# A change to a kernel

A Trainium2 kernel in raw Bass. Each change is traced through the code before it is run; then its result is given, and at the end why.

## The inputs

From the reference program:

~~~python
kernel_name = 'mk_adaln_d1_jaxref_r8_a8bb87'
~~~

The reference program's inputs, by name, type and shape:

~~~text
L0_attn_hidden_states: float32 [8, 512, 128]
L0_attn_in_proj_w: float32 [512, 128]
L0_attn_conv_w: float32 [256, 1, 4]
L0_attn_conv_b: float32 [256]
L0_attn_x_proj_w: float32 [40, 256]
L0_attn_dt_w: float32 [256, 8]
L0_attn_dt_b: float32 [256]
L0_attn_A_log: float32 [256, 16]
L0_attn_D: float32 [256]
L0_attn_out_proj_w: float32 [128, 256]
L0_ffn_router_w: float32 [128, 8]
L0_ffn_router_b: float32 [8]
L0_ffn_sw1: float32 [128, 256]
L0_ffn_sb1: float32 [256]
L0_ffn_sw2: float32 [256, 128]
L0_ffn_sb2: float32 [128]
L0_ffn_rw1: float32 [8, 128, 256]
L0_ffn_rb1: float32 [8, 256]
L0_ffn_rw2: float32 [8, 256, 128]
L0_ffn_rb2: float32 [8, 128]
L0_c: float32 [8, 128]
L0_wmod: float32 [128, 768]
~~~

## The kernel

This version passes the check below. Parts that the changes do not touch are left out, as marked.

~~~python
from contextlib import ExitStack
import concourse.bass as bass
from concourse import mybir
F32 = mybir.dt.float32
F32R = mybir.dt.float32r
ALU = mybir.AluOpType
ACT = mybir.ActivationFunctionType
AX = mybir.AxisListType
B, L, DM = 8, 512, 128
DI = 2 * DM
NS = 16
R = 8
KC = 4
E, H = 8, 256
P = 128
NT = L // P
Q = DI // P
HQ = H // P
NG = 4
NC = NS // NG
CH = NC * Q
M_UP = (E + 1) * HQ
GROUPS = 2
EG = E // GROUPS
DOWNS = GROUPS * NT
UN = 2 * CH
NU = NG // 2
EPS = 1e-5
GATE_MIN = 0.25
STATE_RING = 4
DECAY_RING = 8
AHEAD = 6
BC_RING = 2
MIX_AT = {8: (0,), 9: (1,), 10: (2,), 11: (3, 4), 12: (5,), 13: (6, 7)}
ROW_RB1, ROW_SB1, ROW_CONVB, ROW_DTB, ROW_D, ROWS = 0, 16, 18, 20, 22, 24
SA, CA, GA, SB, CB, GB = range(6)
class Batch:
    def __init__(self, index, parity):
        self.i = index
        self.p = parity
def adaln_mamba_moe_kernel(nc, x, in_proj_w, conv_w, conv_b, x_proj_w, dt_w, dt_b, a_log, d_skip,
                           out_proj_w, router_w, router_b, sw1, sb1, sw2, sb2, rw1, rb1, rw2, rb2,
                           cond, wmod, out):
    bc_dram = nc.dram_tensor("bc_rows", [B, 2 * NS, L], F32).ap()
    with ExitStack() as ctx:
        def sb(name, shape, dtype=F32):
            return ctx.enter_context(nc.sbuf_tensor(name, shape, dtype))
        def sem(name):
            return ctx.enter_context(nc.semaphore(name))
# ... lines 50 to 67 left out
        before = sb("before", [P, E, E], mybir.dt.bfloat16)
# ... lines 69 to 75 left out
        decay = sb("decay", [P, DECAY_RING, NU, L])
# ... lines 77 to 109 left out
        xp_raw = raw[0:2 * NS + R, 2048:2048 + DI]
        dt_raw = raw[:, 2560:2560 + Q * (2 * NS + R)].rearrange("p (q r) -> p q r", q=Q)
        out_raw = raw[:, 3072:3072 + DI]
        vec_raw = raw[0:ROWS, 3584:3584 + P]
        cond_raw = raw[0:B, 3712:3712 + DM]
        condT = raw[:, 3840:3840 + B]
        a_raw = raw[:, 3904:3904 + Q * NS].rearrange("p (q n) -> p q n", q=Q)
        wmod_sb = raw[:, 5120:5120 + 6 * DM]
        up_raw = raw[:, 5888:5888 + (E + 1) * H].rearrange("p (e h) -> p e h", e=E + 1)
        psum = ctx.enter_context(nc.psum_tensor("psum", [P, 8, 512], F32))
        Y = (psum[:, 0, :], psum[:, 1, :])
        IN = psum[:, 2:4, :]
        A = (psum[:, 4, :], psum[:, 5, :])
        OUTP = psum[:, 6, :]
        G_ROWS = psum[:, 6:8, :].rearrange("p a c -> p (a c)")
        MISC = psum[:, 7, :]
        MOD = psum[:, 6, 0:6 * B]
        cond_in = sem("condition_in")
        vec_in = sem("vectors_in")
        taps_in = sem("convolution_in")
        proj_in = sem("projections_in")
        experts_in = sem("experts_in")
        x_in = sem("x_in")
        x1_in = sem("residual_in")
        bc_stored = sem("bc_stored")
        b_in = [sem(f"b_in{i}") for i in range(BC_RING)]
        c_in = [sem(f"c_in{i}") for i in range(BC_RING)]
        out_stored = sem("out_stored")
        const_made = sem("const_made")
        raw_ready = sem("conv_scaled")
        set_mm = sem("setup_matmul")
        set_ev = sem("setup_evacuated")
        cond_silu = sem("cond_silu")
        gate_steps = sem("gate_steps")
        a_exp = sem("a_exp")
        bn_done = sem("bn_done")
        stats_done = sem("stats_done")
        rstd_eps = sem("rstd_eps")
        rstd_done = sem("rstd_done")
        xhat_done = sem("xhat_done")
        xT_done = sem("xT_done")
        h_done = sem("h_done")
        conv_done = sem("conv_done")
        xb_done = sem("xb_done")
        z_done = sem("z_done")
        zs_done = sem("zs_done")
        xproj_done = sem("xproj_done")
        bcdt_done = sem("bcdt_done")
        dt_done = sem("dt_done")
        sp_abs = sem("softplus_abs")
        sp_relu = sem("softplus_relu")
        delta_step = sem("delta_steps")
        sp_exp = sem("softplus_exp")
        sp_ln = sem("softplus_ln")
        delta_done = sem("delta_done")
        skip_done = sem("skip_done")
        du_done = sem("du_done")
        decay_done = sem("decay_done")
        input_done = sem("input_done")
        scan_done = sem("scan_done")
        read_done = sem("readout_done")
        yacc_done = sem("yacc_done")
        skip_acc = sem("skip_accumulated")
        gT_done = sem("gT_done")
        g_tr = sem("g_transposed")
        g_done = sem("g_done")
        oproj_done = sem("oproj_done")
        att_done = sem("attention_rows_done")
        attT_done = sem("attention_transposed")
        x1_done = sem("x1_done")
        bn2_done = sem("bn2_done")
        stats2_done = sem("stats2_done")
        rstd2_eps = sem("rstd2_eps")
        rstd2_done = sem("rstd2_done")
        xhat2_done = sem("xhat2_done")
        x1T_done = sem("x1T_done")
        h2_done = sem("h2_done")
        h2_high = sem("h2_high")
        h2_split = sem("h2_split")
        up_high = sem("up_high")
        up_split = sem("up_split")
        router_mm = sem("router_matmul")
        lg_step = sem("router_logits_steps")
        router_exp = sem("router_exp")
        prob_step = sem("router_prob_steps")
        w9_done = sem("weights_done")
        w9T_mm = sem("weights_transposed")
        w9T_done = sem("weightsT_done")
        up_done = sem("up_done")
        gelu_done = sem("gelu_done")
        down_done = sem("down_done")
        shared_done = sem("shared_done")
        mixmul_done = sem("mixmul_done")
        mixT_done = sem("mix_accumulated")
        acc_done = sem("expert_rows_done")
        accT_done = sem("experts_transposed")
        out_done = sem("out_done")
        silu_table = sem("silu_table_loaded")
        exp_table = sem("exp_table_loaded")
        gelu_table = sem("gelu_table_loaded")
        block = ctx.enter_context(nc.Block())
        def units_after(b, u):
            return b.i * UN + (u + 1)
        def unit(u):
            return u // (2 * Q), (u // 2) % Q, NU * (u % 2)
        CONSTS = 8
        EXPERT_LOADS = 8 * 16
        MM_COND, MM_MOD, MM_TAPS, MM_PROJ, MM_VEC = range(1, 6)
        EV_MOD, EV_TAPS, EV_PROJ, EV_VEC = range(1, 5)
        def mixed_after(a, j):
            return mixmul_done, DOWNS * a.i + j + 1
        UP_RING = (A[0], A[1], OUTP)
        def is_last(b):
            return isinstance(b.i, int) and b.i == B - 1
        def residual_tile(b):
            return x_sb[:, :, :] if is_last(b) else x1[:, :, :]
        def pipeline(eng, slots, setup=None):
            slots(None, None, None, Batch(0, 0))
            if setup:
                setup()
            slots(None, None, Batch(0, 0), Batch(1, 1))
            for i in range(B + 1):
                slots(*(Batch(k, k % 2) if 0 <= k < B else None for k in (i, i - 1, i + 1, i + 2)))
        @block.sync
        def _(sp):
# ... lines 235 to 259 left out
            def load_bc(b, pair):
                slot = pair % BC_RING
                for which, arrived in enumerate((b_in[slot], c_in[slot])):
                    if not (isinstance(b.i, int) and b.i * NC + pair < BC_RING):
                        sp.wait_ge(read_done if which else input_done,
                                   units_after(b, 2 * Q * (pair - BC_RING) + 2 * Q - 1))
                    src = bc_dram[b.i, which * NS + pair * NG:which * NS + (pair + 1) * NG, :]
                    sp.dma_start(bc[:, slot, which, :, :].rearrange("p n t -> p (n t)"),
                                 src.rearrange("n t -> (n t)").partition_broadcast(P)
                                 ).then_inc(arrived, 16)
            def load_x(m):
                sp.dma_start(x_sb[:, :, :], x[m.i].rearrange("(t p) d -> p t d", p=P)
                             ).then_inc(x_in, 16)
            def load_residual(b):
                sp.dma_start(residual_tile(b), x[b.i].rearrange("(t p) d -> p t d", p=P)
                             ).then_inc(x1_in, 16)
# ... lines 276 to 305 left out
        def _(pool):
# ... lines 307 to 319 left out
            def make_rstd(which, stats, eps_added, done, b):
                pool.wait_ge(stats, b.i + 1)
                pool.tensor_tensor(rstd[:, which, :], mean_var[:, which, :, 1], eps_tile,
                                   ALU.add).then_inc(eps_added, 1)
                pool.wait_ge(eps_added, b.i + 1)
                pool.tensor_tensor(rstd[:, which, :], rstd[:, which, :], minus_half,
                                   ALU.pow).then_inc(done, 1)
            def readout(b, u, paced=True):
                pair, q, first = unit(u)
                if u % (2 * Q) == 0:
                    pool.wait_ge(c_in[pair % BC_RING], b.i * 32 + 16 * (pair // BC_RING + 1))
                if paced:
                    pool.wait_ge(input_done, units_after(b, u + 1))
                pool.wait_ge(scan_done, units_after(b, u))
                pool.tensor_tensor(state[:, u % STATE_RING, :, :], state[:, u % STATE_RING, :, :],
                                   bc[:, pair % BC_RING, 1, first:first + NU, :],
                                   ALU.mult).then_inc(read_done, 1)
            def slots(b, a, n, m):
                if a:
                    readout(a, UN - 1, paced=b is not None)
                for u in range(UN - 1):
                    if b:
                        readout(b, u)
                    if a and u == 2:
                        make_rstd(1, stats2_done, rstd2_eps, rstd2_done, a)
                    if m and u == 5:
                        make_rstd(0, stats_done, rstd_eps, rstd_done, m)
            pipeline(pool, slots)
        @block.tensor
        def _(pe):
# ... lines 350 to 378 left out
            def y_start(b):
                if not (isinstance(b.i, int) and b.i == 0):
                    pe.wait_ge(gT_done, b.i)
                pe.wait_ge(skip_done, Q * b.i + Q)
                for q in range(Q):
                    for t in range(NT):
                        last = nc.tensor.matmul(Y[q][:, t * P:(t + 1) * P],
                                                skip[:, q, t * P:(t + 1) * P], ident[:, :],
                                                start=(t == 0), stop=False, is_transpose=True,
                                                skip_group_check=True)
                last.then_inc(skip_acc, 1)
            def y_add(b, u):
                _, q, _ = unit(u)
                pe.wait_ge(read_done, units_after(b, u))
                for s in range(NU):
                    for t in range(NT):
                        last = nc.tensor.matmul(Y[q][:, t * P:(t + 1) * P],
                                                state[:, u % STATE_RING, s, t * P:(t + 1) * P],
                                                ident[:, :], start=False,
                                                stop=(u in (UN - 3, UN - 1) and s == NU - 1),
                                                is_transpose=True, skip_group_check=True)
                last.then_inc(yacc_done, 1)
            def x_transpose(m, n, a):
                pe.wait_ge(xhat_done, m.i + 1)
                if a:
                    pe.wait_ge(w9T_done, a.i + 1)
                elif n:
                    pe.wait_ge(bcdt_done, n.i + 1)
                for t in range(NT):
                    last = nc.tensor.transpose(MISC[:, t * P:(t + 1) * P], x_sb[:, t, :], ident[:, :])
                last.then_inc(xT_done, 1)
            def conv_in(n, q):
                if q == 0:
                    if isinstance(n.i, int) and n.i == 0:
                        pe.wait_ge(set_ev, EV_TAPS)
                    pe.wait_ge(h_done, n.i + 1)
                    if not (isinstance(n.i, int) and n.i < 3):
                        pe.wait_ge(mixmul_done, DOWNS * (n.i - 2))
                    elif n.i > 0:
                        pe.wait_ge(zs_done, 2 * n.i)
                for k in range(KC):
                    last = nc.tensor.matmul(A[q], conv_in_wT[:, q, k, :], h_sb[:, k:k + L],
                                            start=(k == 0), stop=(k == KC - 1))
                last.then_inc(conv_done, 1)
            def z_proj(n, half):
                pe.wait_ge(sp_abs, Q * n.i + half + 1)
                for t in range(2):
                    rows_of = KC - 1 + (2 * half + t) * P
                    last = nc.tensor.matmul(A[half][:, t * DI:(t + 1) * DI],
                                            h_sb[:, rows_of:rows_of + P],
                                            z_wT[:, :], start=True, stop=True)
                last.then_inc(z_done, 1)
            def x_proj(n):
                if isinstance(n.i, int) and n.i == 0:
                    pe.wait_ge(set_ev, EV_PROJ)
                pe.wait_ge(xb_done, Q * n.i + Q)
                for q in range(Q):
                    last = nc.tensor.matmul(MISC[0:2 * NS + R, :], xp_wT[:, q, :], du[:, n.p, q, :],
                                            start=(q == 0), stop=(q == Q - 1))
                last.then_inc(xproj_done, 1)
            def dt_proj(n, q):
                pe.wait_ge(bcdt_done, n.i + 1)
                nc.tensor.matmul(A[q], dt_wT[2 * NS:2 * NS + R, q, :],
                                 bcdt[2 * NS:2 * NS + R, :], start=True,
                                 stop=True).then_inc(dt_done, 1)
            def g_transpose(a, n):
                pe.wait_ge(gT_done, a.i + 1)
                if not (isinstance(a.i, int) and a.i == 0):
                    pe.wait_ge(out_done, a.i)
                if n:
                    pe.wait_ge(bcdt_done, n.i + 1)
                else:
                    pe.wait_ge(w9T_done, a.i)
                for q in range(Q):
                    for t in range(NT):
                        last = nc.tensor.transpose(G_ROWS[:, q * L + t * P:q * L + (t + 1) * P],
                                                   gT[:, t, q * P:(q + 1) * P], ident[:, :])
                last.then_inc(g_tr, 1)
            def out_proj(a):
                pe.wait_ge(g_done, a.i + 1)
                for q in range(Q):
                    last = nc.tensor.matmul(OUTP, out_wT[:, q, :], g_soft[:, q, :],
                                            start=(q == 0), stop=(q == Q - 1))
                last.then_inc(oproj_done, 1)
            def att_transpose(a):
                pe.wait_ge(att_done, a.i + 1)
                for t in range(NT):
                    last = nc.tensor.transpose(OUTP[:, t * DM:(t + 1) * DM],
                                               turned[:, t * P:(t + 1) * P], ident[:, :])
                last.then_inc(attT_done, 1)
            def keep_busy(a, n, count):
                if n:
                    pe.wait_ge(zs_done, 2 * n.i + 2)
                else:
                    pe.wait_ge(mixmul_done, DOWNS * a.i)
                for k in range(count):
                    nc.tensor.transpose(A[1][:, 0:P], ident[:, :], ident[:, :])
            def x1_transpose(a):
                pe.wait_ge(xhat2_done, a.i + 1)
                for t in range(NT):
                    last = nc.tensor.transpose(MISC[:, t * P:(t + 1) * P], xhat2[:, t, :], ident[:, :])
                last.then_inc(x1T_done, 1)
            def router(a):
                if isinstance(a.i, int) and a.i == 0:
                    pe.wait_ge(experts_in, EXPERT_LOADS)
                pe.wait_ge(h2_high, a.i + 1)
                for t in range(NT):
                    last = nc.tensor.matmul(MISC[:, t * E:(t + 1) * E], h2[:, t * P:(t + 1) * P],
                                            router_sb[:, :], start=True, stop=True)
                last.then_inc(router_mm, 1)
# ... lines 489 to 499 left out
                    pe.wait_ge(zs_done, 2 * n.i + m + 1)
                else:
                    pe.wait_ge(mixmul_done, DOWNS * a.i)
                cols = slice((m % HQ) * P, (m % HQ + 1) * P)
                high, low = up_hi[:, m // HQ, cols], up_lo[:, m // HQ, cols]
                nc.tensor.matmul(bank, high, h2_hi[:, :], start=True, stop=False)
                nc.tensor.matmul(bank, high, h2_lo[:, :], start=False, stop=False)
                nc.tensor.matmul(bank, low, h2_hi[:, :], start=False,
                                 stop=True).then_inc(up_done, 1)
            def weights_transpose(a):
                pe.wait_ge(w9_done, a.i + 1)
                pe.wait_ge(lg_step, 3 * a.i + 1)
                for t in range(NT):
                    last = nc.tensor.transpose(MISC[0:E + 1, t * P:(t + 1) * P], w9[:, t, :],
                                               ident[:, :])
                last.then_inc(w9T_mm, 1)
            def shared_down(a):
                pe.wait_ge(gelu_done, M_UP * a.i + M_UP)
                pe.wait_ge(w9T_done, a.i + 1)
                for q in range(HQ):
                    nc.tensor.matmul(OUTP, down_w[:, E, q, :], h1[:, E * HQ + q, :],
                                     start=(q == 0), stop=False, skip_group_check=True)
                nc.tensor.matmul(OUTP, down_bias[:, :], w9T[:, :], start=False, stop=False,
                                 skip_group_check=True).then_inc(shared_done, 1)
            def down(a, j):
                group, t = j // NT, j % NT
                ts = slice(t * P, (t + 1) * P)
                if j < 2:
                    pe.wait_ge(gelu_done, M_UP * a.i + M_UP - 2 + j)
                else:
                    pe.wait_ge(*mixed_after(a, j - 2))
                for e in range(EG):
                    for q in range(HQ):
                        last = nc.tensor.matmul(A[j % 2][:, e * DM:(e + 1) * DM],
                                                h1[:, (group * EG + e) * HQ + q, ts],
                                                down_w[:, group * EG + e, q, :],
                                                start=(q == 0), stop=(q == HQ - 1))
                last.then_inc(down_done, 1)
            def mix_add(a, j):
                t = j % NT
                pe.wait_ge(*mixed_after(a, j))
                for e in range(EG):
                    last = nc.tensor.matmul(OUTP[:, t * P:(t + 1) * P], mix[:, j % 2, e, :],
                                            ident[:, :], start=False,
                                            stop=(j == DOWNS - 1 and e == EG - 1),
                                            is_transpose=True, skip_group_check=True)
                last.then_inc(mixT_done, 1)
            def acc_transpose(a):
                pe.wait_ge(acc_done, a.i + 1)
                for t in range(NT):
                    last = nc.tensor.transpose(OUTP[:, t * DM:(t + 1) * DM],
                                               turned[:, t * P:(t + 1) * P], ident[:, :])
                last.then_inc(accT_done, 1)
            def slots(b, a, n, m):
                if n:
                    conv_in(n, 0)
                if a:
                    y_add(a, UN - 3)
                if n:
                    conv_in(n, 1)
                if a:
                    y_add(a, UN - 2)
                    y_add(a, UN - 1)
                if n:
                    x_proj(n)
                if a:
                    g_transpose(a, n)
                if b:
                    y_start(b)
                if a:
                    out_proj(a)
                if n:
                    dt_proj(n, 0)
                if a:
                    att_transpose(a)
                if n:
                    dt_proj(n, 1)
                if b:
                    y_add(b, 0)
                if n:
                    z_proj(n, 0)
                    z_proj(n, 1)
                if b:
                    y_add(b, 1)
                if a:
                    keep_busy(a, n, 14)
                    x1_transpose(a)
                    keep_busy(a, n, 12)
                    router(a)
                for k in range(M_UP):
                    if a:
                        up(a, n, k)
                    if b and k in (2, 8, 14):
                        y_add(b, 2 + (k - 2) // 6)
                if a:
                    weights_transpose(a)
                    shared_down(a)
                    down(a, 0)
                if b:
                    y_add(b, 5)
                if a:
                    down(a, 1)
                if b:
                    y_add(b, 6)
                for u in range(8, UN - 2):
                    for j in MIX_AT[u]:
                        if a and j + 2 < DOWNS:
                            down(a, j + 2)
                        if a:
                            mix_add(a, j)
                    if m and u == 10:
                        x_transpose(m, n, a)
                    if b:
                        y_add(b, u - 1)
                if a:
                    acc_transpose(a)
            pipeline(pe, slots, setup)
        @block.scalar
        def _(act):
            loads = [
                (cond_in, cond_raw, cond),
                (cond_in, wmod_sb, wmod),
                (vec_in, vec_raw[ROW_RB1:ROW_SB1, :], rb1.rearrange("e (q p) -> (e q) p", p=P)),
                (vec_in, vec_raw[ROW_SB1:ROW_CONVB, :], sb1.rearrange("(q p) -> q p", p=P)),
                (vec_in, vec_raw[ROW_CONVB:ROW_DTB, :], conv_b.rearrange("(q p) -> q p", p=P)),
                (vec_in, vec_raw[ROW_DTB:ROW_D, :], dt_b.rearrange("(q p) -> q p", p=P)),
                (vec_in, vec_raw[ROW_D:ROWS, :], d_skip.rearrange("(q p) -> q p", p=P)),
                (vec_in, a_raw, a_log.rearrange("(q p) n -> p q n", p=P)),
            ]
            for arrived, dst, src in loads:
                act.dma_start(dst, src).then_inc(arrived, 16)
            act.wait_ge(set_mm, MM_COND)
            nc.scalar.activation(condT, psum[:, 2, 0:B], ACT.Silu).then_inc(cond_silu, 1)
            def setup():
                act.wait_ge(vec_in, 6 * 16)
                nc.scalar.activation(a_neg[:, :, :], a_raw, ACT.Exp).then_inc(a_exp, 1)
            def load_silu_table(n):
                if not (isinstance(n.i, int) and n.i == 0):
                    act.wait_ge(silu_table, n.i)
                nc.scalar.activation(table_scratch[:, 0:1], eps_tile[:, 0:1],
                                     ACT.Silu).then_inc(silu_table, 1)
            def load_gelu_table(a):
                if not (isinstance(a.i, int) and a.i == 0):
                    act.wait_ge(gelu_table, a.i)
                nc.scalar.activation(table_scratch[:, 2:3], eps_tile[:, 0:1],
                                     ACT.Gelu).then_inc(gelu_table, 1)
            def load_exp_table(a):
                if not (isinstance(a.i, int) and a.i == 0):
                    act.wait_ge(exp_table, a.i)
                nc.scalar.activation(table_scratch[:, 1:2], eps_tile[:, 0:1],
                                     ACT.Exp).then_inc(exp_table, 1)
            def decays(b, u):
                pair, q, first = unit(u)
                r = u % DECAY_RING
                if u == 0:
                    act.wait_ge(delta_done, Q * b.i + Q)
                if not (isinstance(b.i, int) and b.i == 0 and u < DECAY_RING):
                    act.wait_ge(scan_done, units_after(b, u - DECAY_RING))
                for s in range(NU):
                    k = pair * NG + first + s
                    last = nc.scalar.activation(decay[:, r, s, 1:L], delta[:, b.p, q, 1:L], ACT.Exp,
                                                scale=a_neg[:, q, k:k + 1])
                last.then_inc(decay_done, 1)
            def h_rows(n):
                act.wait_ge(xT_done, n.i + 1)
                if not (isinstance(n.i, int) and n.i == 0):
                    act.wait_ge(z_done, 2 * n.i)
                else:
                    act.wait_ge(set_ev, EV_MOD)
                nc.scalar.activation(h_sb[:, KC - 1:KC - 1 + L], MISC, ACT.Identity,
                                     scale=modT[:, 1, bass.ds(n.i, 1)],
                                     bias=modT[:, 0, bass.ds(n.i, 1)]).then_inc(h_done, 1)
            def x_silu(n, q):
                if q == 0 and not (isinstance(n.i, int) and n.i < 2):
                    act.wait_ge(input_done, (n.i - 1) * UN)
                if q == 0 and n.i == 0:
                    act.wait_ge(set_ev, EV_VEC)
                act.wait_ge(conv_done, Q * n.i + q + 1)
                nc.scalar.activation(du[:, n.p, q, :], A[q], ACT.Silu,
                                     bias=vec[:, ROW_CONVB + q:ROW_CONVB + q + 1]
                                     ).then_inc(xb_done, 1)
            def skip_term(n):
                act.wait_ge(delta_done, Q * n.i + Q)
                for q in range(Q):
                    act.wait_ge(xb_done, Q * n.i + q + 1)
                    nc.scalar.activation(skip[:, q, :], du[:, n.p, q, :], ACT.Identity,
                                         scale=vec[:, ROW_D + q:ROW_D + q + 1]).then_inc(skip_done, 1)
            def z_gate(n):
                if not (isinstance(n.i, int) and n.i < 2):
                    act.wait_ge(gT_done, n.i - 1)
                zs = z_silu[:, n.p, :, :].rearrange("p t c -> p (t c)")
                for j in range(2):
                    act.wait_ge(z_done, 2 * n.i + j + 1)
                    nc.scalar.activation(zs[:, j * 512:(j + 1) * 512], A[j],
                                         ACT.Silu).then_inc(zs_done, 1)
            def bcdt_rows(n):
                act.wait_ge(xproj_done, n.i + 1)
                if not (isinstance(n.i, int) and n.i == 0):
                    act.wait_ge(bc_stored, n.i * 16)
                    act.wait_ge(dt_done, Q * n.i)
                nc.scalar.activation(bcdt[:, :], MISC[0:2 * NS + R, :], ACT.Copy).then_inc(bcdt_done, 1)
            def softplus_relu(n, q):
                act.wait_ge(dt_done, Q * n.i + q + 1)
                nc.scalar.activation(delta[:, n.p, q, :], A[q], ACT.Relu,
                                     bias=vec[:, ROW_DTB + q:ROW_DTB + q + 1]).then_inc(sp_relu, 1)
            def softplus_abs(n, q, b):
                if b:
                    act.wait_ge(skip_acc, b.i + 1)
                act.wait_ge(dt_done, Q * n.i + q + 1)
                nc.scalar.activation(skip[:, q, :], A[q], ACT.Abs,
                                     bias=vec[:, ROW_DTB + q:ROW_DTB + q + 1]).then_inc(sp_abs, 1)
            def softplus_exp(n, a):
                act.wait_ge(sp_abs, Q * n.i + Q)
                if a:
                    act.wait_ge(oproj_done, a.i + 1)
                elif n.i > 0:
                    act.wait_ge(delta_done, Q * n.i)
                nc.scalar.activation(g_soft[:, :, :], skip[:, :, :], ACT.Exp,
                                     scale=-1.0).then_inc(sp_exp, 1)
            def softplus_log(n):
                act.wait_ge(sp_exp, n.i + 1)
                nc.scalar.activation(skip[:, :, :], g_soft[:, :, :], ACT.Ln,
                                     bias=1.0).then_inc(sp_ln, 1)
            def g_rows(a, n):
                act.wait_ge(g_tr, a.i + 1)
                act.wait_ge(delta_done, Q * a.i + 2 * Q if n or isinstance(a.i, int) and a.i < B - 1
                            else Q * B)
                nc.scalar.activation(g_soft[:, :, :].rearrange("p q t -> p (q t)"), G_ROWS,
                                     ACT.Copy).then_inc(g_done, 1)
            def att_rows(a):
                act.wait_ge(oproj_done, a.i + 1)
                nc.scalar.activation(turned[:, :], OUTP, ACT.Copy,
                                     scale=gateT[:, 0, bass.ds(a.i, 1)]).then_inc(att_done, 1)
            def mix_scaled(a, j):
                group, t = j // NT, j % NT
                if j == 0:
                    act.wait_ge(w9_done, a.i + 1)
                act.wait_ge(down_done, DOWNS * a.i + j + 1)
                if j >= 2:
                    act.wait_ge(mixT_done, DOWNS * a.i + j - 1)
                for e in range(EG):
                    last = nc.scalar.activation(mix[:, j % 2, e, :],
                                                A[j % 2][:, e * DM:(e + 1) * DM], ACT.Copy,
                                                scale=w9[:, t, group * EG + e:group * EG + e + 1])
                last.then_inc(mixmul_done, 1)
            def acc_rows(a):
                act.wait_ge(mixT_done, DOWNS * a.i + DOWNS)
                nc.scalar.activation(turned[:, :], OUTP, ACT.Copy,
                                     scale=gateT[:, 1, bass.ds(a.i, 1)]).then_inc(acc_done, 1)
            def h2_rows(a):
                act.wait_ge(x1T_done, a.i + 1)
                nc.scalar.activation(h2[:, :], MISC, ACT.Identity, scale=modT[:, 3, bass.ds(a.i, 1)],
                                     bias=modT[:, 2, bass.ds(a.i, 1)]).then_inc(h2_done, 1)
                nc.scalar.activation(h2_hi[:, :], MISC, ACT.Identity,
                                     scale=modT[:, 3, bass.ds(a.i, 1)],
                                     bias=modT[:, 2, bass.ds(a.i, 1)]).then_inc(h2_high, 1)
            def router_e(a):
                act.wait_ge(lg_step, 3 * a.i + 3)
                nc.scalar.activation(ex[:, :, :], lg[:, :, :], ACT.Exp).then_inc(router_exp, 1)
            def weights_out(a):
                act.wait_ge(w9T_mm, a.i + 1)
                if not (isinstance(a.i, int) and a.i == 0):
                    act.wait_ge(shared_done, a.i)
                nc.scalar.activation(w9T[:, :], MISC[0:E + 1, :], ACT.Copy).then_inc(w9T_done, 1)
            def gelu(a, m):
                act.wait_ge(up_done, M_UP * a.i + m + 1)
                if m == 0 and not (isinstance(a.i, int) and a.i == 0):
                    act.wait_ge(down_done, DOWNS * a.i)
                bias = ROW_RB1 + m
                nc.scalar.activation(h1[:, m, :], UP_RING[m % 3], ACT.Gelu,
                                     bias=vec[:, bias:bias + 1]).then_inc(gelu_done, 1)
            def slots(b, a, n, m):
                if n:
                    load_silu_table(n)
                    x_silu(n, 0)
                    x_silu(n, 1)
                    bcdt_rows(n)
                if a:
                    g_rows(a, n)
                    att_rows(a)
                for q in range(Q):
                    if n:
                        softplus_relu(n, q)
                        softplus_abs(n, q, b)
                if n and n.i > 0:
                    z_gate(n)
                if n:
                    softplus_exp(n, a)
                if a:
                    load_exp_table(a)
                    h2_rows(a)
                if b:
                    decays(b, AHEAD)
                    decays(b, AHEAD + 1)
                if a:
                    router_e(a)
                    load_gelu_table(a)
                    for k in range(M_UP):
                        gelu(a, k)
                    weights_out(a)
                if n:
                    softplus_log(n)
                if b:
                    decays(b, AHEAD + 2)
                for j in range(DOWNS - 1):
                    if b:
                        decays(b, AHEAD + 3 + j)
                    if n and j in (4, 5):
                        decays(n, j - 4)
                    if m and j == 6:
                        h_rows(m)
                    if a:
                        mix_scaled(a, j)
                if n:
                    decays(n, 2)
                if a:
                    mix_scaled(a, DOWNS - 1)
                    acc_rows(a)
                if n:
                    skip_term(n)
                    for u in range(3, AHEAD):
                        decays(n, u)
                    if n.i == 0:
                        z_gate(n)
            pipeline(act, slots, setup)
        @block.vector
        def _(dve):
            nc.vector.memset(h_sb[:, 0:KC - 1], 0.0)
            nc.vector.memset(decay[:, :, :, 0:1], 0.0)
            def setup():
                dve.wait_ge(taps_in, 2 * 16)
                for q in range(Q):
                    for k in range(KC):
                        last = nc.vector.tensor_scalar(conv_in_raw[:, q, k, :], in_raw[:, q, :],
                                                       conv_raw[:, q, k:k + 1], None, ALU.mult)
                last.then_inc(raw_ready, 1)
                dve.wait_ge(set_mm, MM_MOD)
                for j in range(4):
                    last = nc.vector.tensor_scalar(modT[:, j, :], MOD[:, j * B:(j + 1) * B],
                                                   float(j % 2), None, ALU.add)
                last.then_inc(set_ev, 1)
                raw_gates = MOD[:, 4 * B:6 * B].rearrange("p (g b) -> p g b", g=2)
                nc.vector.tensor_scalar(gate_sign[:, :, :], raw_gates, 0.0, 2.0, ALU.is_ge,
                                        ALU.mult).then_inc(gate_steps, 1)
                nc.vector.tensor_scalar(gateT[:, :, :], raw_gates, -1.0, GATE_MIN, ALU.mult,
                                        ALU.max).then_inc(gate_steps, 1)
                dve.wait_ge(gate_steps, 2)
                nc.vector.tensor_tensor(gateT[:, :, :], gateT[:, :, :], raw_gates,
                                        ALU.max).then_inc(gate_steps, 1)
                dve.wait_ge(gate_steps, 3)
                nc.vector.scalar_tensor_tensor(out=gateT[:, :, :], in0=gate_sign[:, :, :],
                                               scalar=-1.0, in1=gateT[:, :, :], op0=ALU.add,
                                               op1=ALU.mult).then_inc(gate_steps, 1)
                dve.wait_ge(set_mm, MM_TAPS)
                for q in range(Q):
                    last = nc.vector.tensor_copy(
                        conv_in_wT[:, q, :, :].rearrange("p k c -> p (k c)"), psum[:, 4 + q, :])
                last.then_inc(set_ev, 1)
                dve.wait_ge(set_mm, MM_PROJ)
                nc.vector.tensor_copy(z_wT[:, :], psum[:, 0, 0:DI])
                nc.vector.tensor_copy(out_wT[:, :, :].rearrange("p q d -> p (q d)"),
                                      psum[:, 0, DI:2 * DI])
                nc.vector.tensor_copy(small_w[0:2 * NS + R, :], psum[0:2 * NS + R, 1, 0:DI])
                for q in range(Q):
                    last = nc.vector.tensor_copy(xp_wT[:, q, :],
                                                 psum[:, 1, DI + q * 64:DI + q * 64 + 2 * NS + R])
                last.then_inc(set_ev, 1)
                dve.wait_ge(set_mm, MM_VEC)
                nc.vector.tensor_copy(vec[:, :], psum[:, 3, 0:ROWS]).then_inc(set_ev, 1)
                dve.wait_ge(a_exp, 1)
                nc.vector.tensor_scalar(a_neg[:, :, :], a_neg[:, :, :], -1.0, None, ALU.mult)
            def stats(n):
                dve.wait_ge(x_in, 16 * n.i + 16)
                for t in range(NT):
                    last = nc.vector.bn_stats(bn[:, t, :], x_sb[:, t, :])
                last.then_inc(bn_done, 1)
                dve.wait_ge(bn_done, n.i + 1)
                nc.vector.memset(pace, 0.0)
                for t in range(NT):
                    last = nc.vector.bn_aggr(mean_var[:, 0, t, :], bn[:, t, :])
                last.then_inc(stats_done, 1)
            def xhat(n):
                dve.wait_ge(rstd_done, n.i + 1)
                for t in range(NT):
                    last = nc.vector.tensor_scalar(x_sb[:, t, :], x_sb[:, t, :],
                                                   mean_var[:, 0, t, 0:1], rstd[:, 0, t:t + 1],
                                                   ALU.subtract, ALU.mult)
                last.then_inc(xhat_done, 1)
            def make_delta(n):
                e = g_soft[:, :, :]
                d = delta[:, n.p, :, :]
                dve.wait_ge(sp_relu, Q * n.i + Q)
                dve.wait_ge(sp_exp, n.i + 1)
                nc.vector.tensor_tensor(d, d, e, ALU.add).then_inc(delta_step, 1)
                dve.wait_ge(delta_step, 3 * n.i + 1)
                dve.wait_ge(sp_ln, n.i + 1)
                nc.vector.tensor_scalar(e, e, 1.0, 1.0, ALU.add,
                                        ALU.subtract).then_inc(delta_step, 1)
                dve.wait_ge(delta_step, 3 * n.i + 2)
                nc.vector.tensor_tensor(d, d, e, ALU.subtract).then_inc(delta_step, 1)
                dve.wait_ge(delta_step, 3 * n.i + 3)
                for q in range(Q):
                    nc.vector.tensor_tensor(delta[:, n.p, q, :], delta[:, n.p, q, :],
                                            skip[:, q, :], ALU.add).then_inc(delta_done, 1)
            def delta_x(n):
                dve.wait_ge(delta_done, Q * n.i + Q)
                dve.wait_ge(xproj_done, n.i + 1)
                dve.wait_ge(skip_done, Q * n.i + Q)
                nc.vector.tensor_tensor(du[:, n.p, :, :], du[:, n.p, :, :], delta[:, n.p, :, :],
                                        ALU.mult).then_inc(du_done, 1)
            def scan_input(b, u):
                pair, q, first = unit(u)
                if u == 0:
                    dve.wait_ge(du_done, b.i + 1)
                if u % (2 * Q) == 0:
                    dve.wait_ge(b_in[pair % BC_RING], b.i * 32 + 16 * (pair // BC_RING + 1))
                if not (isinstance(b.i, int) and b.i == 0 and u == 0):
                    dve.wait_ge(scan_done, units_after(b, u - 1))
                nc.vector.tensor_tensor(IN, bc[:, pair % BC_RING, 0, first:first + NU, :],
                                        du[:, b.p, q:q + 1, :].broadcast_to([P, NU, L]),
                                        ALU.mult).then_inc(input_done, 1)
            def scan(b, u):
                dve.wait_ge(decay_done, units_after(b, u))
                if not (isinstance(b.i, int) and b.i == 0 and u < STATE_RING):
                    dve.wait_ge(yacc_done, units_after(b, u - STATE_RING))
                dve.wait_ge(input_done, units_after(b, u))
                nc.vector.tensor_tensor_scan(
                    state[:, u % STATE_RING, :, :].rearrange("p n t -> p (n t)"),
                    decay[:, u % DECAY_RING, :, :].rearrange("p n t -> p (n t)"),
                    IN.rearrange("p n t -> p (n t)"), 0.0, ALU.mult, ALU.add).then_inc(scan_done, 1)
            def gate_y(a):
                dve.wait_ge(yacc_done, units_after(a, UN - 1))
                dve.wait_ge(zs_done, 2 * a.i + 2)
                if not (isinstance(a.i, int) and a.i == 0):
                    dve.wait_ge(mixT_done, DOWNS * a.i)
                nc.vector.tensor_tensor(
                    gT.rearrange("p t (q c) -> p q t c", q=Q),
                    psum[:, 0:2, :].rearrange("p q (t c) -> p q t c", t=NT),
                    z_silu[:, a.p, :, :].rearrange("p t (q c) -> p q t c", q=Q),
                    ALU.mult).then_inc(gT_done, 1)
            def residual(a):
                x1_tile = residual_tile(a)
                dve.wait_ge(x1_in, 16 * a.i + 16)
                dve.wait_ge(attT_done, a.i + 1)
                nc.vector.tensor_tensor(x1_tile, OUTP.rearrange("p (t d) -> p t d", t=NT), x1_tile,
                                        ALU.add).then_inc(x1_done, 1)
                dve.wait_ge(x1_done, a.i + 1)
                for t in range(NT):
                    last = nc.vector.bn_stats(bn[:, t, :], x1_tile[:, t, :])
                last.then_inc(bn2_done, 1)
                dve.wait_ge(bn2_done, a.i + 1)
                nc.vector.memset(pace, 0.0)
                for t in range(NT):
                    last = nc.vector.bn_aggr(mean_var[:, 1, t, :], bn[:, t, :])
                last.then_inc(stats2_done, 1)
            def x1hat(a):
                x1_tile = residual_tile(a)
                dve.wait_ge(rstd2_done, a.i + 1)
                if not (isinstance(a.i, int) and a.i == 0):
                    dve.wait_ge(out_stored, 16 * a.i)
                for t in range(NT):
                    last = nc.vector.tensor_scalar(xhat2[:, t, :], x1_tile[:, t, :],
                                                   mean_var[:, 1, t, 0:1], rstd[:, 1, t:t + 1],
                                                   ALU.subtract, ALU.mult)
                last.then_inc(xhat2_done, 1)
            def logits(a):
                if isinstance(a.i, int) and a.i == 0:
                    dve.wait_ge(experts_in, EXPERT_LOADS)
                dve.wait_ge(router_mm, a.i + 1)
                dve.wait_ge(g_tr, a.i + 1)
                nc.vector.tensor_tensor(lg[:, :, :], MISC[:, 0:NT * E].rearrange("p (t e) -> p t e", t=NT),
                                        router_bias[:, :].unsqueeze(1).broadcast_to([P, NT, E]),
                                        ALU.add).then_inc(lg_step, 1)
                dve.wait_ge(lg_step, 3 * a.i + 1)
                nc.vector.tensor_reduce(rmax, lg[:, :, :], AX.X, ALU.max).then_inc(lg_step, 1)
                dve.wait_ge(lg_step, 3 * a.i + 2)
                nc.vector.tensor_tensor(lg[:, :, :], lg[:, :, :],
                                        rmax.unsqueeze(2).broadcast_to([P, NT, E]),
                                        ALU.subtract).then_inc(lg_step, 1)
            def top2(a):
# ... lines 980 to 990 left out
                other = pr[:, :, :].unsqueeze(2).broadcast_to([P, NT, E, E])
                nc.vector.tensor_tensor(gt_eq[:, 1, :, :, :], other, mine, ALU.is_equal
                                        ).then_inc(prob_step, 1)
                nc.vector.tensor_tensor(gt_eq[:, 0, :, :, :], other, mine, ALU.is_gt
                                        ).then_inc(prob_step, 1)
                dve.wait_ge(prob_step, k + 5)
                nc.vector.tensor_tensor(
                    gt_eq[:, 1, :, :, :], gt_eq[:, 1, :, :, :],
                    before[:, :, :].unsqueeze(1).broadcast_to([P, NT, E, E]),
                    ALU.mult).then_inc(prob_step, 1)
                dve.wait_ge(prob_step, k + 6)
                nc.vector.tensor_tensor(gt_eq[:, 0, :, :, :], gt_eq[:, 0, :, :, :],
                                        gt_eq[:, 1, :, :, :], ALU.add).then_inc(prob_step, 1)
                dve.wait_ge(prob_step, k + 7)
                nc.vector.tensor_reduce(rank[:, :, :], gt_eq[:, 0, :, :, :], AX.X,
                                        ALU.add).then_inc(prob_step, 1)
                dve.wait_ge(prob_step, k + 8)
                nc.vector.scalar_tensor_tensor(out=w9[:, :, 0:E], in0=rank[:, :, :], scalar=1.5,
                                               in1=pr[:, :, :], op0=ALU.is_lt,
                                               op1=ALU.mult).then_inc(w9_done, 1)
            def split_up_weights():
                dve.wait_ge(experts_in, EXPERT_LOADS)
                nc.vector.tensor_copy(up_hi[:, :, :], up_raw).then_inc(up_high, 1)
                dve.wait_ge(up_high, 1)
                nc.vector.tensor_tensor(up_lo[:, :, :], up_raw, up_hi[:, :, :].bitcast(F32),
                                        ALU.subtract).then_inc(up_split, 1)
            def split_h2(a):
                dve.wait_ge(h2_high, a.i + 1)
                if not (isinstance(a.i, int) and a.i == 0):
                    dve.wait_ge(up_done, M_UP * a.i)
                nc.vector.tensor_tensor(h2_lo[:, :], h2[:, :], h2_hi[:, :].bitcast(F32),
                                        ALU.subtract).then_inc(h2_split, 1)
            def finish(a):
                dve.wait_ge(accT_done, a.i + 1)
                nc.vector.tensor_tensor(out_sb[:, :, :], OUTP.rearrange("p (t d) -> p t d", t=NT),
                                        residual_tile(a), ALU.add).then_inc(out_done, 1)
            def slots(b, a, n, m):
                if b:
                    scan_input(b, 0)
                    scan(b, 0)
                    scan_input(b, 1)
                if a:
                    gate_y(a)
                if b:
                    scan(b, 1)
                    scan_input(b, 2)
                    scan(b, 2)
                if b:
                    scan_input(b, 3)
                if a:
                    residual(a)
                if b:
                    scan(b, 3)
                if a:
                    x1hat(a)
                if b:
                    scan_input(b, 4)
                if a:
                    split_h2(a)
                    logits(a)
                if b:
                    scan(b, 4)
                    scan_input(b, 5)
                    scan(b, 5)
                if a:
                    top2(a)
                if b:
                    scan_input(b, 6)
                if m:
                    stats(m)
                if b:
                    scan(b, 6)
                if m:
                    xhat(m)
                if n and n.i == 0:
                    split_up_weights()
                if b:
                    scan_input(b, 7)
                    scan(b, 7)
                if n:
                    make_delta(n)
                for u in range(8, UN):
                    if b:
                        scan_input(b, u)
                    if a:
                        if u == UN - 1:
                            finish(a)
                    if b:
                        scan(b, u)
                    if n and u == 12:
                        delta_x(n)
            pipeline(dve, slots, setup)
_INS = ["L0_attn_hidden_states", "L0_attn_in_proj_w", "L0_attn_conv_w", "L0_attn_conv_b",
        "L0_attn_x_proj_w", "L0_attn_dt_w", "L0_attn_dt_b", "L0_attn_A_log", "L0_attn_D",
        "L0_attn_out_proj_w", "L0_ffn_router_w", "L0_ffn_router_b", "L0_ffn_sw1", "L0_ffn_sb1",
        "L0_ffn_sw2", "L0_ffn_sb2", "L0_ffn_rw1", "L0_ffn_rb1", "L0_ffn_rw2", "L0_ffn_rb2",
        "L0_c", "L0_wmod"]
_OUTS = [((B, L, DM), "float32")]
def kernel(**inputs):
    import numpy as _np
    import concourse.bacc as _bacc
    from concourse import mybir as _mybir
    from concourse.bass_utils import run_bass_kernel_spmd as _run
    nc = _bacc.Bacc("TRN2", target_bir_lowering=False, num_devices=1)
    arrays, args = {}, []
    for name in _INS:
        a = _np.ascontiguousarray(inputs[name])
        arrays[f"in_{name}_dram"] = a
        args.append(nc.dram_tensor(f"in_{name}_dram", a.shape, _mybir.dt.from_np(a.dtype),
                                   kind="ExternalInput").ap())
    for i, (shape, dtype) in enumerate(_OUTS):
        dt = _mybir.dt.from_np(_np.dtype(dtype))
        args.append(nc.dram_tensor(f"out_{i}_dram", shape, dt, kind="ExternalOutput").ap())
    adaln_mamba_moe_kernel(nc, *args)
    r = _run(nc, [arrays], core_ids=[0])
    return r.results[0]["out_0_dram"]
~~~

## The check

Each version is built for the chip and then run in the instruction-level simulator with its race detector on. The run must end, and the outputs must be finite and agree with the reference within bounds. A version can fail by a data race, a semaphore race, a deadlock, NaN or inf, wrong values, a read of memory that it has not written, or a refusal by the build. The simulator fills memory that was never written with NaN and refuses most reads of bytes that still belong to an earlier tile. The race detector takes semaphore waits and drains, with what follows from them, as order. Queue order serves between TensorE's matmuls and transposes, except in the row-tile case below; on another engine it does not order a compute instruction's write after an earlier compute instruction's read, whatever the distance. It also counts as data races, when nothing orders them, two engines on one PSUM bank and 32-partition quadrant, reads included; two matmuls from different row tiles of one tiling mode into one bank and quadrant; and two Pool instructions in which different Q7 cores both read or both write the same 16 partitions, the cores being counted from each operand's start partition. A wait on an engine's compute instruction covers its earlier compute instructions. Most reads of SBUF or PSUM bytes last written under another tensor's name are refused, padding included.

## Change 1, to the kernel above

~~~diff
--- before.py
+++ after.py
@@ -554,14 +554,16 @@
                 if n:
                     conv_in(n, 0)
                 if a:
+                    y_add(a, UN - 4)
+                if n:
+                    conv_in(n, 1)
+                if a:
                     y_add(a, UN - 3)
-                if n:
-                    conv_in(n, 1)
-                if a:
                     y_add(a, UN - 2)
+                if n:
+                    x_proj(n)
+                if a:
                     y_add(a, UN - 1)
-                if n:
-                    x_proj(n)
                 if a:
                     g_transpose(a, n)
                 if b:
@@ -609,7 +611,7 @@
                             mix_add(a, j)
                     if m and u == 10:
                         x_transpose(m, n, a)
-                    if b:
+                    if b and u < UN - 3:
                         y_add(b, u - 1)
                 if a:
                     acc_transpose(a)
@@ -804,6 +806,8 @@
                 for j in range(DOWNS - 1):
                     if b:
                         decays(b, AHEAD + 3 + j)
+                    if n and j == 3:
+                        skip_term(n)
                     if n and j in (4, 5):
                         decays(n, j - 4)
                     if m and j == 6:
@@ -816,7 +820,6 @@
                     mix_scaled(a, DOWNS - 1)
                     acc_rows(a)
                 if n:
-                    skip_term(n)
                     for u in range(3, AHEAD):
                         decays(n, u)
                     if n.i == 0:
@@ -1045,11 +1048,11 @@
                     x1hat(a)
                 if b:
                     scan_input(b, 4)
+                    scan(b, 4)
                 if a:
                     split_h2(a)
                     logits(a)
                 if b:
-                    scan(b, 4)
                     scan_input(b, 5)
                     scan(b, 5)
                 if a:
~~~

### Trace

1. The hunks.
   - PE, slot start: unit 12 (`UN - 4`) of batch a is added after `conv_in(n, 0)`, units 13 and 14 after `conv_in(n, 1)`, and unit 15 after `x_proj(n)`. Touched: Y banks 0-1, A banks 4-5, MISC bank 7, `yacc_done`.
   - PE loop: `y_add(b, u - 1)` only for u < 13.
   - ACT: `skip_term(n)` moves from after the mix loop to j == 3. Touched: `skip`, `du`, `skip_done`.
   - DVE: `scan(b, 4)` moves ahead of `split_h2` and `logits`. Touched: state slot 0, IN banks 2-3, `scan_done`.

2. Is each unit added once and in order? UN = 16. Units 0-6 are explicit. The loop runs u = 8..13, and the guard keeps u = 8..12, giving units 7..11. The next slot adds 12, 13, 14, 15 before `y_start(b)`. `yacc_done` still rises 1..16 in unit order. For batch 7, slot i = 8 has a = 7 and b, n None, so the four adds run there. The `stop` units 13 (q = 0) and 15 (q = 1) remain the last of each bank.

3. Does the later unit 12 starve a scan? Within slot b, `scan(b, 15)` needs unit 11, count 16b+12, which is issued at u = 12. In the next slot `scan(b, 0)` waits for `units_after(b, -4)`, the old unit 12. PE reaches it after `conv_in(n, 0)`, whose waits are `h_done` (previous slot, j == 6) and `mixmul_done` 8(n.i-2), or `zs_done` for n.i = 1, 2. All come from ACT's previous slot. The tail of that slot includes `decays(n, 5)`, which needs old unit 13 scanned, hence yacc of unit 9. No cycle.

4. Is state slot 0 overwritten early? `scan(b, 0)` waits for count 16b-3, exactly units 0..12 of the old batch. Slots 1-3 match units 13-15 likewise.

5. Unit 15 now follows `x_proj(n)`. Could that close a cycle? `x_proj` waits for `xb_done`. `x_silu(n)` waits for `conv_done` of both halves and for `input_done` (n.i-1)*16, all inputs of a, issued a slot ago. PE has issued both `conv_in` calls. Units 13 and 14 need readouts from the previous slot; the readout of 14 is paced on input 15. Readout of 15 is paced on `scan_input(b, 0)`, which waits only for `scan_done` of a and the du and B loads. Closed.

6. `xproj_done` no longer implies unit 15 was added. Who relied on it? `bcdt_rows` has its own waits on `bc_stored` and `dt_done`. MISC's last reader, `h_rows(n)`, is covered by `h_done`. `softplus_relu(n, q)` overwrites `delta[n.p]`, last read by `decays(a, 15)`; it waits for `dt_done`, and `dt_proj` still follows `y_add(a, UN - 1)`, whose wait reaches back through read, scan and `decay_done`. Matmuls complete in program order according to the Trainium skill (TensorE page), so the chain holds.

7. Bank ownership: `x_proj` writes bank 7, the adds banks 0-1. `gate_y(a)` still waits for all 16 adds, and `y_start(b)` waits for `gT_done`. No second engine enters.

8. `skip_term(n)` at j == 3: could it block ACT forever? It waits for `delta_done` 2n+2. `make_delta` follows `scan(b, 7)`, needing decay 7, yacc of unit 3 and top2. Inputs `sp_relu`, `sp_exp`, `sp_ln`, `router_exp` and the gelus all precede it on ACT. PE's y_add 3 sits at k = 8 among the ups. Nothing needs `mix_scaled` 3 or decay 13. ACT would wait for the same count one trip later in `decays(n, 0)`.

9. Is `skip` still read when overwritten? DVE's read finishes at `delta_done`. ACT's own Ln write and Exp read are closed through `sp_ln` and `sp_exp` into `make_delta`. PE's `y_start(b)` read closed at `skip_acc` before `softplus_abs`. The du read precedes `delta_x`, which waits for `skip_done`. With n.i = 0, b is None and PE has not read `skip`.

10. `scan(b, 4)` earlier: it needs decay 4 (previous slot), input 4 just issued, and `yacc_done` 16b+1. PE's `y_add(b, 0)` stands behind g_transpose, out_proj, att_transpose and dt_proj. Their DVE input is `gate_y(a)`, issued before. Neither `split_h2` nor `logits` is needed. `scan_input(b, 5)` still waits for `scan_done`, protecting IN. `logits` keeps `router_mm` and `g_tr`.

11. Parts of sync and setup, and of `up` and `top2`, are left out; all counter totals are unchanged.

12. The riskiest new access is the scan writing state slot 0 while unit 12 is postponed across the slot; `dve.wait_ge(yacc_done, units_after(b, u - STATE_RING))` closes it. For `skip`, the `delta_done` wait closes it. No fault was found, so a pass is forecast.

Verdict before the run: it passes the check (chance of passing: 93 in 100).

### Result

The version failed with a data race.

~~~text
RaceCondition: Single-core race (core 0)
READ(decay) without proper synchronization with prior op WRITE(decay) which is Activation instruction #71, but this READ is only synchronized with Activation instructions through #70.
Prior Instruction I-4425 : ACT Activation wait:S[scan_done]>=7 out=[dt.float32@decay_set+6145:[[8192, 128], [1, 511]]] in=[dt.float32@delta_set+513:[[2048, 128], [1, 511]], 0, dt.float32@a_neg_set+28:[[32, 128], [1, 1]], 0] func=ActivationFunctionType.Exp 
Current Instruction I-6031 : DVE TensorScalarPtr wait:S[input_done]>=15 out=[dt.float32@state_set+2048:[[4096, 128], [1, 1024]]] in=[dt.float32@decay_set+6144:[[8192, 128], [1, 1024]], 0, dt.float32@psum_set+1024:[[4096, 128], [1, 1024]]] op0=AluOpType.mult reverse0=False op1=AluOpType.add reverse1=False apply_transpose=False is_tensor_scalar_addr=False is_scalar_tensor_tensor=True is_tensor_tensor_scan=True negate_second_output=False  update:S[scan_done]++1
~~~

## Trying a fix

The `READ` is `scan(b, 14)` of batch 0: ring slot 6 at +6144, `input_done` 15. The `WRITE`, Activation #71, is the first activation of `decays(b, 14)`, with `scan_done` 7 and `a_neg` offset 28. `scan` waits for `decay_done` 15, but ACT issues decays b13, n0, b14, n1, b15, so their counts are 14, 15, 16, 17, 18. Count 15 is reached by the next batch's unit 0; unit 15's wait for 16 is short by two. Before the change `skip_term(n)` followed all of them, and `delta_x(n)`, ahead of scans 13 to 15, waited for its `skip_done`. Moving `skip_term(n)` to `j == 3` removed that cover. A repair can make each count mean its own unit. Issuing n0 and n1 after b15 does so for both units and for the last batch, without special counts in `scan`.

~~~diff
--- before.py
+++ after.py
@@ -809,6 +809,7 @@
                     if n and j == 3:
                         skip_term(n)
-                    if n and j in (4, 5):
-                        decays(n, j - 4)
+                    if n and j == 6:
+                        decays(n, 0)
+                        decays(n, 1)
                     if m and j == 6:
                         h_rows(m)
~~~

Decays now rise in unit order over the batch boundary, so counts 15 and 16 cover units 14 and 15 in every slot. Totals and buffers are unchanged. The two moved decays need only scans 8 and 9, which never wait for them, and `h_rows(m)` still follows in the same trip, so no cycle appears. The remaining risk is another access that leaned on the late `skip_done`, perhaps in a left-out line; the printed readers have their own waits. Chance of passing: 88 in 100.

The patched version passed the check.

The run bears out that ordered issue closes the race, and the check reported no second fault; the patched version was not run on a chip. It cures the fault and keeps every hunk of the change, giving up the early issue of `decays(n, 0)` and `decays(n, 1)` between b's last decays. "need only scans 8 and 9" is false: `decays(n, 0)` also waits for `delta_done`. No other printed wait uses `decay_done`.

## Why change 1 failed

A wait for at least a count, on a semaphore that one engine's compute instructions raise, covers the increments that come first in issue order, whichever batch they belong to. ACT is one queue with one `decay_done`, so the order of its printed calls decides which unit a count names.

The short count is in the passing kernel too. There `delta_x(n)`, on DVE between the scans of units 12 and 13, waited for a `skip_done` raised behind all of the batch's decays. That wait was written for `du`, and ordered the decays by the way.

A chip could be harmed by the failing version: no other printed wait of batch 0 holds the scan for unit 14's decays, so it may read unit 6's values or a partial write. Whether the timing would meet the gap was not run.

The trace in hindsight. Steps 8 and 9 handled the moved `skip_term(n)` but asked only about blocking and about `skip` and `du`. Step 9 even quoted the key wait, `delta_x`, "which waits for `skip_done`", without asking what else on ACT that wait had covered. Step 8's "Nothing needs `mix_scaled` 3 or decay 13" looked for cycles only. Step 11 took unchanged counter totals as enough, although the order of increments is what matters.

No step compared the wait `dve.wait_ge(decay_done, units_after(b, u))` with the interleaved calls `decays(b, AHEAD + 3 + j)` and `decays(n, j - 4)`, all of them printed. Step 6 relied on the same counter: it reached back from `y_add(a, UN - 1)` "through read, scan and `decay_done`" to `decays(a, 15)`. Where a next batch is interleaved, `scan(a, 15)` waits for a count that `decays(a, 14)` already supplies, so that chain does not hold in the failing version. It does in the patched version. Step 12 then ranked the wrong access as riskiest.

The ring count for `yacc_done` in step 4 is right.

To carry over. When an instruction that raises a semaphore moves earlier on its queue, list the earlier reads and writes its waiter used to cover, and check that each that matters is still ordered by some wait, directly or through a chain. Where one counter serves two interleaved batches, count increments in issue order.
